# A change to a kernel

A Trainium2 kernel in Tile. Each change is traced through the code before it is run; then its result is given, and at the end why.

## The inputs

From the reference program:

~~~python
kernel_name = 'mk_conv_preact_d2_conv_nchw96_fb47f2'
~~~

The reference program's inputs, by name, type and shape:

~~~text
x: float32 [8, 96, 128, 128]
L0_conv_W_is: float32 [384, 96, 1, 3]
L0_conv_b_is: float32 [384]
L0_conv_W_ss: float32 [384, 96, 3]
L0_conv_b_ss: float32 [384]
L1_conv_dec_filters: float32 [384, 1, 6, 6]
L1_conv_rec_w: float32 [96, 4, 6, 6]
L1_conv_ln_w: float32 [96]
L1_conv_ln_b: float32 [96]
L1_conv_se_w1: float32 [18, 288]
L1_conv_se_b1: float32 [18]
L1_conv_se_w2: float32 [288, 18]
L1_conv_se_b2: float32 [288]
L1_conv_in_proj_w: float32 [384, 96]
L1_conv_conv_w: float32 [192, 1, 3, 3]
L1_conv_conv_b: float32 [192]
L1_conv_x_proj_w: float32 [4, 38, 192]
L1_conv_dt_w: float32 [4, 192, 6]
L1_conv_dt_b: float32 [4, 192]
L1_conv_A_logs: float32 [768, 16]
L1_conv_Ds: float32 [768]
L1_conv_out_norm_w: float32 [192]
L1_conv_out_norm_b: float32 [192]
L1_conv_out_proj_w: float32 [96, 192]
~~~

## The kernel

This version passes the check below. Parts that the changes do not touch are left out, as marked.

~~~python
from contextlib import ExitStack
import concourse.bass as bass
import concourse.tile as tile
from concourse import mybir
from concourse._compat import with_exitstack
F32 = mybir.dt.float32
AF = mybir.ActivationFunctionType
ALU = mybir.AluOpType
AX = mybir.AxisListType
PSUM = bass.MemoryType.PSUM
DRAM = bass.MemoryType.DRAM
B, C, H, W = 8, 96, 128, 128
H2, W2 = H // 2, W // 2
L = H2 * W2
DI = 192
NS = 16
NG = 3
RB = 4
# ... lines 19 to 21 left out
CH = 512
NCHK = L // CH
GN = 2
NSHORT = 12
# ... lines 26 to 48 left out
def forward_kernel(ctx: ExitStack, tc: tile.TileContext, i, out):
# ... lines 50 to 70 left out
    with ExitStack() as s:
        wp = s.enter_context(tc.tile_pool(name="l0w", bufs=1))
        blk = s.enter_context(tc.tile_pool(name="l0blk", bufs=2))
# ... lines 74 to 82 left out
        def place(lanes, chunk, src):
            for m in range(3):
                nc.sync.dma_start(wq[lanes, chunk, m, 0:96], src[:, m, :])
                nc.sync.dma_start(wq[lanes, chunk, m, 96:128], src[:, 3, 32 * m:32 * m + 32])
# ... lines 87 to 105 left out
        for k in range(NBLK):
            xb = blk.tile([128, B, RB * W], F32, name="xb")
# ... lines 108 to 112 left out
        with tc.tile_pool(name="gn0ps", bufs=2, space=PSUM) as ps:
# ... lines 114 to 126 left out
        ps = s.enter_context(tc.tile_pool(name="l0ps", bufs=2, space=PSUM))
        for k in range(NBLK):
            rows = slice(k * RB, (k + 1) * RB)
            xb = blk.tile([128, B, RB * W], F32, name="xb")
# ... lines 131 to 144 left out
            for r in range(RB):
                hn = hk[:, r + 1] if r + 1 < RB else hx[(k + 1) % 2][:, 0]
                for hf in range(2):
# ... lines 148 to 170 left out
                    nc.gpsimd.tensor_add(x1b[:, bs, r * W:(r + 1) * W], xb[0:96, bs, r * W:(r + 1) * W], hv)
            for b in range(B):
                nc.vector.bn_stats(st1[:, b, k, :], x1b[:, b, :])
            for r in range(RB):
                at = [((r + 2) % 4, k + (r + 2) // 4)]
                if k == 0 and r in (1, 2):
                    at.append((2 - r, 0))
                if k == NBLK - 1 and r in (1, 2):
                    at.append((4 - r, NBLK))
                for q, t in at:
                    for g in range(GW):
                        nc.sync.dma_start(x1dst[g, q, :, :, t, :], x1b[16 * g:16 * g + 16, :, r * W:(r + 1) * W])
        sc1 = wp.tile([C, B], F32, name="sc1")
        bi1 = wp.tile([C, B], F32, name="bi1")
        with tc.tile_pool(name="gn1ps", bufs=2, space=PSUM) as pn:
            group_norm_affine(nc, wp, pn, gmat, eps, st1, sc1, bi1, "g1")
            rep = wq[0:C, 0:2].rearrange("p a m k -> p (a m) k")
            for g in range(GW):
                nc.vector.tensor_copy(rep[:, g, :].rearrange("p (k c) -> p k c", c=16),
                                      rep3[:, g // 2, 16 * (g % 2):16 * (g % 2) + 16].unsqueeze(1).to_broadcast([C, 8, 16]))
                for src, dst in ((sc1, scr), (bi1, bir)):
                    pr = pn.tile([128, B], F32, name="pr", tag="gn_ps")
                    nc.tensor.matmul(pr, rep[:, g, :], src, start=True, stop=True)
                    nc.vector.tensor_copy(dst[:, g, :], pr)
    with ExitStack() as s:
        wp = s.enter_context(tc.tile_pool(name="bw", bufs=1))
# ... lines 197 to 207 left out
        with tc.tile_pool(name="setup", bufs=1) as su, tc.tile_pool(name="setps", bufs=1, space=PSUM) as sps:
            cm = su.tile([C, 2, 2], F32, name="cm")
            nc.vector.tensor_reduce(cm, cen, AX.X, ALU.add)
            nc.vector.tensor_scalar_mul(cm, cm, -1.0 / C)
            nc.vector.tensor_tensor(cen, cen, cm.unsqueeze(3).to_broadcast([C, 2, 2, C]), ALU.add)
# ... lines 213 to 225 left out
            for px in range(2):
                for q in range(4):
                    for hf in range(2):
                        nc.sync.dma_start(
                            wl[64 * px + 16 * q:64 * px + 16 * q + 16, hf].rearrange("p g y x f -> p (g y x f)"),
                            i["dec"][64 * px + 32 * (q % 2) + 16 * hf:64 * px + 32 * (q % 2) + 16 * hf + 16, :])
            nc.vector.memset(w8, 0.0)
            for px in range(2):
                for p2 in range(2):
                    ln = slice(64 * px + 32 * p2, 64 * px + 32 * p2 + 32)
# ... lines 236 to 242 left out
            nc.sync.dma_start(zrow, ww[:, 0, 0:W2])
# ... lines 244 to 252 left out
            for oy in range(2):
                ln = slice(64 * oy, 64 * oy + 64)
                for p2 in range(2):
                    for ty in range(2):
                        y = 2 * ty + oy - p2
                        if 0 <= y <= 2:
                            for hf in range(2):
                                for px in range(2):
                                    nc.vector.tensor_copy(w8[ln, :, hf, ty, :, 4 * px + 2 * p2:4 * px + 2 * p2 + 2],
                                                          wl[ln, hf, :, y, :, 2 * px:2 * px + 2])
# ... lines 263 to 284 left out
        sg = s.enter_context(tc.tile_pool(name="bsg", bufs=NSHORT))
        io = s.enter_context(tc.tile_pool(name="bio", bufs=2))
        bcp = s.enter_context(tc.tile_pool(name="bbc", bufs=6))
        sp = s.enter_context(tc.tile_pool(name="bs", bufs=2))
        psh = s.enter_context(tc.tile_pool(name="bpsh", bufs=2, space=PSUM))
        psy = s.enter_context(tc.tile_pool(name="bpsy", bufs=1, space=PSUM))
        ps = s.enter_context(tc.tile_pool(name="bps", bufs=3, space=PSUM))
        def short(name):
            return sg.tile([128, 512], F32, name=name, tag="short")
        xw = wp.tile([128, 2, 2, 128], F32, name="xw")
        nc.vector.memset(xw, 0.0)
        for odr in range(2):
            bc0, dt0 = (0, 64) if odr == 0 else (64, 0)
            for kk in range(2):
                k = odr + 2 * kk
                for part_i, (d0, m) in enumerate(((0, 128), (128, 64))):
                    for t in range(2):
                        for j in range(GN):
                            nc.sync.dma_start(
                                xw[0:m, odr, part_i, bc0 + 32 * kk + GN * t + j:bc0 + 32 * kk + 32:2 * GN],
                                i["xprojT"][d0:d0 + m, k, 6 + NS * t + j:6 + NS * t + NS:GN])
                    nc.sync.dma_start(xw[0:m, odr, part_i, dt0 + 32 * kk:dt0 + 32 * kk + 6],
                                      i["xprojT"][d0:d0 + m, k, 0:6])
# ... lines 308 to 329 left out
        parts = ((0, 128), (128, 64))
        on = wp.tile([128, 128], F32, name="on")
        nc.vector.memset(on, 1.0 / DI)
        ceny = wp.tile([128, 2, DI], F32, name="ceny")
        nc.vector.memset(ceny, 0.0)
        for part_i, (d0, m) in enumerate(parts):
            nc.sync.dma_start(ceny[0:m, part_i, d0:d0 + m], i["ident"][0:m, 0:m])
        nc.vector.tensor_scalar_add(ceny, ceny, -1.0 / DI)
        nc.sync.dma_start(ceny[64:128, 1, :], ceny[0:64, 1, :])
        cend = wp.tile([128, 2, DI], F32, name="cend")
# ... lines 340 to 346 stand in the diff
            nc.vector.tensor_reduce(dsum[0:m, part_i:part_i + 1], dsk[0:m, part_i, :], AX.X, ALU.add)
# ... lines 348 to 356 stand in the diff
        b1 = wp.tile([18, 1], F32, name="b1")
        nc.sync.dma_start(b1, i["se_b1"])
        w2 = wp.tile([18, GW, 128], F32, name="w2")
        nc.vector.memset(w2, 0.0)
        b2n = wp.tile([128, GW], F32, name="b2n")
        nc.vector.memset(b2n, 1e4)
        for oy in range(2):
            for f in range(3):
                for hf in range(2):
                    ch = slice(32 * f + 16 * hf, 32 * f + 16 * hf + 16)
# ... lines 367 to 369 left out
        nc.vector.tensor_scalar_mul(w1, w1, 1.0 / L)
        nc.vector.tensor_scalar_mul(b2n, b2n, -1.0)
        xps = [wp.tile([C + 1, 18, W2 + 2], F32, name=f"xp{t}") for t in range(2)]
        for t in xps:
            nc.vector.memset(t, 0.0)
            nc.vector.memset(t[C:C + 1, :, 1:W2 + 1], 1.0)
        turn_u = wp.tile([128, W2, TURN], F32, name="turn_u")
# ... lines 377 to 383 left out
        def pin():
            traced = tc.nc.cur_bb.bb.instructions
            for ins in traced[seen[0]:]:
                prev = pinned.get(ins.engine)
                if prev is not None:
# ... lines 389 to 392 left out
        class Job:
            def __init__(self, due, gen, after=(), take=(), give=(), urgent=0, slot=-1):
                self.slot = slot
                self.due, self.rank, self.gen, self.after = due, due - urgent, gen, list(after)
                self.take, self.give = take, give
                self.started, self.done, self.at = False, False, 0
            def advance(self, now):
                self.at = now
                self.next = next(self.gen, None)
                if self.next is None:
# ... lines 403 to 409 stand in the diff
            return all(free[r] >= names.count(r) for r in names)
        def write(left, engines):
            moved = True
            able = [job for job in jobs if job.started or
                    job.due <= now[0] and job.slot <= at_slot[0] and all(a.done and a.at < now[0] for a in job.after)]
            while moved:
                moved = False
                for job in able:
                    if job.done:
                        continue
                    if not job.started:
                        if not takes(job.take):
                            continue
                        for r in job.take:
                            free[r] -= 1
                        job.started = True
                        job.advance(now[0] - 99)
                        job.at = now[0] - 99
                    while not job.done:
                        eng, us, wait, take, give = job.next
                        if eng not in engines or now[0] < job.at + (wait if wait < 3 else 2 * wait) or not takes(take):
# ... lines 431 to 434 left out
                        for r in take:
                            free[r] -= 1
                        held = give
                        job.advance(now[0])
                        for r in held:
                            free[r] += 1
                        moved = True
                    if job.done:
                        jobs.remove(job)
        def add(due, gen, after=(), take=(), give=(), urgent=0, slot=-1):
            job = Job(due, gen, after, take, give, urgent, slot)
            jobs.append(job)
            jobs.sort(key=lambda j: j.rank)
            return job
        EARLY, LATE = ("SP", "PE", "ACT"), ("DVE", "POOL")
        BANK, SHORT, NONE = ("bank",), ("short",), ()
        def hasten(job):
            if not job.done and job.rank > -1e9:
                job.due, job.rank = min(job.due, now[0]), -1e9
                for a in job.after:
                    hasten(a)
        def drain(until):
            for job in until:
                hasten(job)
            jobs.sort(key=lambda j: j.rank)
            while not all(j.done for j in until):
                big = dict(SP=1e9, PE=1e9, ACT=1e9, DVE=1e9, POOL=1e9)
                write(dict(big), EARLY)
                write(dict(big), LATE)
                now[0] += 1
                pin()
        def analysis(b, begin, end):
            part = io.tile([96, GW, H2 // 16], F32, name="part")
            llss, us, made, was = {}, {}, {}, {}
            NJ = H2 // 16
            def due(j, o=0.0):
                return begin + (end - begin) * (j + o) / (NJ + 1)
            def bands(j, g):
                yield "SP", 0, 0, NONE, NONE
                if g % 3 == 0:
                    llss[j, g // 3] = short("lls")
                lls = llss[j, g // 3]
                wa = io.tile([128, 6, 128], F32, name="wa")
                nc.sync.dma_start(wa.rearrange("p t c -> p (t c)"), wa_d[:, 6 * 128 * g:6 * 128 * g + 6 * 128])
                raw = io.tile([128, 9, W], F32, name="raw")
                for px in range(2):
                    nc.sync.dma_start(raw[64 * px:64 * px + 64],
                                      x1_d[b, g, :, :, 8 * j:8 * j + 9, :].rearrange("q c t w -> (q c) t w"))
                for px in range(2):
                    yield "ACT", 1.15, (3 if px == 0 else 0), (("ph",) if px == 0 else NONE), (("raw",) if px else NONE)
                    if px == 0:
                        ph = io.tile([128, 9, W2 + 2], F32, name="ph")
                    p = slice(64 * px, 64 * px + 64)
                    nc.scalar.activation(ph[p, :, 1:W2 + 1], raw[p, :, px::2], AF.Identity,
                                         scale=scr[p, g, b:b + 1], bias=bir[p, g, b:b + 1])
                    a, z = (2, W2) if px == 0 else (1, W2 - 1)
                    nc.scalar.copy(ph[p, :, 0:W2 + 2:W2 + 1], ph[p, :, a:z + 1:z - a])
                for ty in range(2):
                    for tx in range(3):
                        yield "PE", 0.87, (1 if ty == tx == 0 else 0), (BANK if ty == tx == 0 else NONE), NONE
                        if ty == tx == 0:
                            pd = ps.tile([128, 8, W2], F32, name="pd", tag="mm")
                        nc.tensor.matmul(pd, wa[:, 3 * ty + tx, :], ph[:, ty:ty + 8, tx:tx + W2],
                                         start=(ty == tx == 0), stop=(ty == 1 and tx == 2))
                yield "ACT", 0.75, 2, NONE, NONE
                pdf = pd.rearrange("p r w -> p (r w)")
                his = short("his")
                nc.scalar.activation(his[0:96], pdf[0:96], AF.Copy, accum_out=part[:, g, j:j + 1])
                yield "ACT", 0.9, 0, NONE, BANK + ("ph", "wa")
                nc.scalar.copy(lls[32 * (g % 3):32 * (g % 3) + 32], pdf[96:128])
                nc.scalar.dma_start(hi_d[b][g, :, 512 * j:512 * j + 512], his[0:96])
            def norm(j, oy):
                yield "PE", 1.72, 1, BANK, NONE
                pm = ps.tile([C, 512], F32, name="pm", tag="mm")
# ... lines 509 to 511 left out
                sq = short("sq")
                nc.scalar.activation(sq[0:C], pm, AF.Square)
                yield "DVE", 0.68, 2, NONE, BANK
                xc = short("xc")
                nc.vector.tensor_copy(xc[0:C], pm)
                yield "PE", 0.86, 1, BANK, NONE
                pv = ps.tile([C, 512], F32, name="pv", tag="mm")
# ... lines 519 to 522 left out
                yield "DVE", 0.8, 2, NONE, BANK
                xp, other = xps[j % 2], xps[(j + 1) % 2]
                x3, v3 = (t.rearrange("p (r w) -> p r w", w=W2) for t in (xc[0:C], pv))
                nc.vector.tensor_mul(xp[0:C, 1 + oy:17 + oy:2, 1:W2 + 1], x3, v3)
                r, k, inside = (0, 0, j > 0) if oy == 0 else (17, 7, j < NJ - 1)
                nc.gpsimd.memset(xp[C:C + 1, r, 1:W2 + 1], 1.0 if inside else 0.0)
                if inside:
                    nc.vector.tensor_mul(other[0:C, 17 - r, 1:W2 + 1], x3[:, k], v3[:, k])
                else:
                    nc.gpsimd.memset(xp[0:C, r, :], 0.0)
            def silu(pre, name):
                yield "ACT", 0.62, 2, NONE, NONE
                e = short("e")
# ... lines 536 to 539 left out
                yield "DVE", 0.68, 2, NONE, BANK
                made[name] = short(name)
                nc.vector.tensor_mul(made[name], pre, e)
            def project(j, part_i):
                d0, m = parts[part_i]
                xp, r = xps[j // 2 % 2], j % 2 * 8
                pc = None
                for tap in range(9):
                    yield "PE", 0.87, (1 if tap == 0 else 0), (BANK if tap == 0 else NONE), NONE
                    if tap == 0:
                        pc = ps.tile([128, 8, W2], F32, name="pc", tag="mm")
                    ty, tx = divmod(tap, 3)
                    nc.tensor.matmul(pc, wc[:, tap, d0:d0 + 128], xp[:, r + ty:r + ty + 8, tx:tx + W2],
                                     start=(tap == 0), stop=(tap == 8))
                yield from silu(pc.rearrange("p r w -> p (r w)"), f"u{j}{part_i}")
                u = made[f"u{j}{part_i}"]
                yield "ACT", 1.45, 2, NONE, NONE
                hl = 8 * j % TURN
                turn = (turn_u if part_i == 0 else turn_r)[0:m, :, hl:hl + 8]
                nc.scalar.copy(turn.rearrange("p w h -> p h w"), u[0:m].rearrange("p (h w) -> p h w", w=W2))
                nc.scalar.dma_start(u_d[b][0, d0:d0 + m, 512 * j:512 * j + 512], u[0:m])
                if part_i == 1:
                    yield "SP", 0, 0, NONE, NONE
                    nc.sync.dma_start(sz_d[b][128:192, 512 * j:512 * j + 512], u[64:128])
            def gate(j):
                yield "PE", 0.86, 1, BANK, NONE
                pz = ps.tile([128, 8, W2], F32, name="pz", tag="mm")
                r = j % 2 * 8
                nc.tensor.matmul(pz, winT, xps[j // 2 % 2][:, r + 1:r + 9, 1:W2 + 1], start=True, stop=True)
# ... lines 569 to 571 left out
            def x_proj(odr, rhs, at):
                bp, dp = (slice(0, 64), slice(64, 128)) if odr == 0 else (slice(64, 128), slice(0, 64))
                yield "PE", 1.72, 1, BANK, NONE
                px = ps.tile([128, 512], F32, name="px", tag="mm")
                for part_i, (d0, m) in enumerate(parts):
                    nc.tensor.matmul(px, xw[0:m, odr, part_i, :], rhs[part_i], start=(part_i == 0), stop=(part_i == 1))
                yield "ACT", 0.68, 2, NONE, BANK
                bcs = short("bcs")
                nc.scalar.activation(bcs, px, AF.Identity, bias=onecol[:, odr:odr + 1])
                yield "ACT", 1.0, 0, NONE, NONE
                for dst, src in ((bc_d[b][odr], bcs[bp.start:bp.start + 32]),
                                 (bc_d[b][odr + 2], bcs[bp.start + 32:bp.start + 64]),
                                 (dt_d[b][dp], bcs[dp])):
                    nc.scalar.dma_start(at(dst), src if odr == 0 else src.rearrange("p (w h) -> p w h", h=TURN))
# ... lines 586 to 601 left out
            def attention():
                yield "DVE", 0.15, 2, NONE, NONE
                pooled = io.tile([96, GW], F32, name="pooled")
                nc.vector.tensor_reduce(pooled, part, AX.X, ALU.add)
                yield "PE", 0.9, 1, BANK, NONE
                p1 = ps.tile([18, 1], F32, name="p1", tag="mm")
                for g in range(GW):
                    nc.tensor.matmul(p1, w1[:, g, :], pooled[:, g:g + 1], start=(g == 0), stop=(g == GW - 1))
                yield "ACT", 0.25, 2, NONE, BANK
                hs = io.tile([18, 1], F32, name="hs")
                nc.scalar.activation(hs, p1, AF.Relu, bias=b1)
                for g in range(GW):
                    yield "PE", 0.2, 1, BANK, NONE
                    p2 = ps.tile([128, 1], F32, name="p2", tag="mm")
                    nc.tensor.matmul(p2, w2[:, g, :], hs, start=True, stop=True)
                    yield "ACT", 0.7, 2, NONE, BANK
                    at = attn[:, g, b:b + 1]
                    nc.scalar.activation(at, p2, AF.Exp, scale=-1.0, bias=b2n[:, g:g + 1])
                    nc.scalar.activation(at, at, AF.Ln, bias=1.0)
                    nc.scalar.activation(at, at, AF.Exp, scale=-1.0)
            def put(at, gen, **more):
                return add(at, gen, urgent=60, **more)
            ends, last_bands = [], []
            normed, rows, old = {}, {}, []
            def conv(j):
                nonlocal old
                at = lambda o: due(j // 2 + 1, 0.5 * (j % 2) + 0.5 * o + 0.25)
                first = list(old)
                seen = [*normed[j // 2], *(normed[j // 2 + 1] if j % 2 and j // 2 + 1 < NJ else [])]
                pr = [put(at(0.3 * q), project(j, q), after=[*seen, *first], take=SHORT * 2, give=SHORT)
                      for q in range(2)]
                gt = put(at(0.2), gate(j), after=normed[j // 2], take=SHORT * 2, give=SHORT * 2)
                rd = put(at(0.6), rows_done(j), after=pr, take=SHORT, give=SHORT * 3)
                rows[j] = [*pr, gt]
                ends.extend([*pr, gt, rd])
                if j % 2:
                    group = [*rows[j - 1], *rows[j]]
                    td = put(at(0.62), turned(j // 2), after=group)
                    cl = [put(at(0.65 + 0.1 * c), columns(j // 2, c), after=group, take=SHORT, give=SHORT)
# ... lines 641 to 643 left out
            for j in range(NJ):
                bd = []
                for g in range(GW):
                    bd.append(put(due(j, 0.16 * g), bands(j, g), after=[bd[g - g % 3]] if g % 3 else [],
                                  take=SHORT * (1 if g % 3 else 2) + ("raw", "wa"), give=SHORT))
                last_bands.extend(bd)
                before = [t for k in (2 * j - 4, 2 * j - 3) for t in rows.get(k, ())]
                n0 = put(due(j + 1), norm(j, 0), after=[*bd, *before, *(normed[j - 1] if j else [])],
                         take=SHORT * 2, give=SHORT * 2)
                n1 = put(due(j + 1, 0.05), norm(j, 1), after=[*bd, *before, n0, *rows.get(2 * j - 2, ())], take=SHORT * 2, give=SHORT * 4)
                normed[j] = [n0, n1]
                if j > 0:
                    conv(2 * j - 1)
# ... lines 657 to 667 stand in the diff
                    nc.scalar.activation(wgs[g][:, t:t + 3], wgs[g][:, t:t + 3], AF.Copy, scale=attn[:, g, b:b + 1])
# ... lines 669 to 675 stand in the diff
                    nc.sync.dma_start(ph[:, 0, :], zrow)
                if j == H2 // 16 - 1:
                    nc.sync.dma_start(ph[:, 8, :], zrow)
                for oy in range(2):
                    m0, m1 = max(8 * j - 1 + oy, 0), min(8 * j + 8 + oy, H2 // 2)
                    t = m0 - (8 * j - 1 + oy)
                    p = 64 * oy
# ... lines 683 to 705 stand in the diff
                for q in range(4):
# ... lines 707 to 719 stand in the diff
                y, t, u, z = (short(n) for n in ("yo", "to", "uo", "zo"))
                for tile_o, src in ((y, y_d[b][0]), (t, y_d[b][1]), (u, u_d[b][0]), (z, sz_d[b])):
                    nc.sync.dma_start(tile_o, src[0:128, o])
                yt, uz = short("yt"), short("uz")
                for tile_o, lower, upper in ((yt, y_d[b][0], y_d[b][1]), (uz, u_d[b][0], sz_d[b])):
                    nc.sync.dma_start(tile_o[0:64], lower[128:192, o])
                    nc.sync.dma_start(tile_o[64:128], upper[128:192, o])
                terms = ((0, 128, ceny, y), (0, 128, ceny, t), (0, 128, cend, u), (1, 128, ceny, yt), (1, 64, cend, uz))
                sq, g, zs = (t, yt), (u, y), (z, uz[64:128])
                pf = [None, None]
                for part_i, (d0, m) in enumerate(parts):
                    for n, (k_i, k, weights, rhs) in enumerate(terms):
                        yield "PE", 0.86, (3 if part_i == n == 0 else 0), (BANK if n == 0 else NONE), NONE
                        if n == 0:
                            pf[part_i] = ps.tile([m, 512], F32, name="pf", tag="mm")
                        nc.tensor.matmul(pf[part_i], weights[0:k, k_i, d0:d0 + m], rhs[0:k],
                                         start=(n == 0), stop=(n == len(terms) - 1))
                for part_i, (d0, m) in enumerate(parts):
                    yield "ACT", 0.6, (2 if part_i == 0 else 0), NONE, NONE
                    nc.scalar.activation(sq[part_i][0:m], pf[part_i], AF.Square)
                for part_i, (d0, m) in enumerate(parts):
                    yield "DVE", 0.68, (2 if part_i == 0 else 0), NONE, BANK
                    nc.vector.tensor_mul(g[part_i][0:m], pf[part_i], zs[part_i][0:m])
                yield "PE", 1.72, 1, BANK, NONE
                pv = ps.tile([C, 512], F32, name="pv", tag="mm")
                for part_i, (d0, m) in enumerate(parts):
                    nc.tensor.matmul(pv, on[0:m, 0:C], sq[part_i][0:m], start=(part_i == 0), stop=(part_i == 1))
                yield "ACT", 1.3, 2, NONE, BANK
# ... lines 748 to 750 left out
                yield "PE", 1.72, 0, BANK, NONE
                po = ps.tile([C, 512], F32, name="po", tag="mm")
                for part_i, (d0, m) in enumerate(parts):
                    nc.tensor.matmul(po, wow[0:m, part_i, 0, :], g[part_i][0:m],
                                     start=(part_i == 0), stop=(part_i == 1))
                yield "DVE", 0.68, 2, NONE, BANK
                nc.vector.tensor_mul(lo[0:C], po, rs[0:C])
                yield "PE", 1.72, 1, BANK, NONE
                pq = ps.tile([C, 512], F32, name="pq", tag="mm")
                for part_i, (d0, m) in enumerate(parts):
                    nc.tensor.matmul(pq, wow[128 - m:128, part_i, 1, :], zs[part_i],
                                     start=(part_i == 0), stop=(part_i == 1))
                yield "DVE", 0.68, 2, NONE, BANK
                nc.vector.tensor_add(lo[0:C], pq, lo[0:C])
                yield "SP", 0, 2, NONE, NONE
# ... lines 766 to 772 stand in the diff
        chunks = [(b, p, c) for b in range(B) for p, c in order]
        PASS = NS // GN // 2
        SLOTS = 6 * PASS
        IMAGE = (2 * SLOTS - 6) * len(order)
        total = SLOTS * len(chunks)
        NBLOCKS = 2 * PASS * len(chunks)
        def place(s):
            ci, slot = divmod(s, SLOTS)
            r, q, k = slot // (3 * PASS), slot // PASS % 3, slot % PASS
            return ci, r, q, 2 * PASS * ci + PASS * r + k, GN * (PASS * r + k)
        def edges(ci):
            return (0, CH - 1) if chunks[ci][1] == 0 else (CH - 1, 0)
# ... lines 785 to 789 left out
        def load_dt(ci):
            b, p, c = chunks[ci]
            yield "SP", 0, 0, NONE, NONE
            dts[ci] = sp.tile([128, CH], F32, name="dt", bufs=1)
            nc.sync.dma_start(dts[ci], dt_d[b][:, c * CH:(c + 1) * CH])
        def softplus(ci, q):
            b, p, c = chunks[ci]
            cs = slice(c * CH, (c + 1) * CH)
            yield "SP", 0, 0, NONE, NONE
            du = sp.tile([128, CH], F32, name="du", bufs=5)
# ... lines 800 to 802 left out
            yield "PE", 0.86, 4, BANK, (("dt",) if q == 2 else NONE)
            pt = ps.tile([128, CH], F32, name="pt", tag="mm")
            nc.tensor.matmul(pt, dw[:, p, q, :], dts[ci], start=True, stop=True)
            yield "ACT", 0.62, 2, NONE, NONE
            dl = sp.tile([128, CH], F32, name="dl", bufs=5)
            nc.scalar.activation(dl, pt, AF.Abs)
            yield "ACT", 1.24, 0, NONE, NONE
            nc.scalar.activation(dl, dl, AF.Exp, scale=-1.0)
            nc.scalar.activation(dl, dl, AF.Ln, bias=1.0)
            yield "DVE", 0.68, 2, NONE, BANK
            nc.vector.scalar_tensor_tensor(dl, pt, 0.0, dl, ALU.max, ALU.add)
            yield "POOL", 1.28, 2, NONE, NONE
            nc.gpsimd.tensor_mul(du, du, dl)
            inputs[ci, q] = [dl, du, None]
        def border(ci, q):
# ... lines 818 to 820 left out
            dl = inputs[ci, q][0]
            if not is_first(ci):
                ac = inputs[ci, q][2] = sp.tile([128, NS], F32, name="ac", bufs=6)
                nc.scalar.activation(ac, av[:, p, q, :], AF.Exp, scale=dl[:, e0:e0 + 1])
# ... lines 825 to 827 left out
            nc.gpsimd.memset(dl[:, e0:e0 + 1], 1e30)
        ready = {}
        def prepare(ci, q, after=()):
            start = {0: 3, 1: 8, 2: 2 * PASS * 2 + 1}[q] + SLOTS * (ci - 1)
            sf = add(now0[0] + halves(start), softplus(ci, q), [*after, dt_job[ci]], take=("dl",), urgent=1000)
            at = SLOTS * (ci - 1) + 3 * PASS + PASS * (q + 1) + 1
            ready[ci, q] = add(now0[0], border(ci, q), [sf], urgent=1500, slot=at if ci else -1)
        bcts, xbs, das, pys, sums, parts_y = {}, {}, {}, {}, {}, {}
        def load_bc(k, cols):
            if k < NBLOCKS:
# ... lines 838 to 844 stand in the diff
                                      bc_d[b][2 * p + h0, n0:n0 + GN, c * CH:c * CH + CH].unsqueeze(0)
                                      .to_broadcast([64, GN, CH]))
        def product(s):
            if s < total:
                ci, r, q, k, n0 = place(s)
                if not ready[ci, q].done:
                    drain([ready[ci, q]])
                dl, du, ac = inputs[ci, q]
                xb = xbs[s] = sp.tile([128, GN, CH], F32, name="xb", bufs=6)
                nc.gpsimd.tensor_mul(xb, du.unsqueeze(1).to_broadcast([128, GN, CH]), bcts[k, 0])
                if ac is not None:
                    e0 = edges(ci)[0]
                    nc.gpsimd.tensor_add(xb[:, :, e0], xb[:, :, e0], ac[:, n0:n0 + GN])
        def decay(s, j):
            if s < total:
                ci, r, q, k, n0 = place(s)
                p = chunks[ci][1]
                if j == 0:
                    das[s] = psh.tile([128, GN, CH], F32, name="da")
                nc.scalar.activation(das[s][:, j], inputs[ci, q][0], AF.Exp, scale=av[:, p, q, n0 + j:n0 + j + 1])
        def by_pool(s):
            return s % PASS == 0
        def halves(s):
            return 2 * s - (s + PASS - 1) // PASS
        def scan(s):
            st = 1 if chunks[s // SLOTS][1] == 0 else -1
            da, xb, h = (t.rearrange("p j l -> p (j l)")[:, ::st]
                         for t in (das[s], xbs[s], xbs[s] if by_pool(s) else das[s]))
            nc.vector.tensor_tensor_scan(h, da, xb, 0.0, ALU.mult, ALU.add)
        def add_up(s):
# ... lines 875 to 877 left out
            ci, r, q, k, n0 = place(s)
            key = ci, r, q
            start = key not in pys
            if start:
                pys[key] = psy.tile([128, CH], F32, name="py")
            for j in range(GN):
                for t in range(CH // 128):
                    nc.tensor.matmul(pys[key][:, 128 * t:128 * t + 128], hc[:, j, 128 * t:128 * t + 128],
                                     ident, is_transpose=True, skip_group_check=True,
                                     start=(start and j == 0 and t == 0),
                                     stop=(s % PASS == PASS - 1 and j == GN - 1 and t == CH // 128 - 1))
            if r == 1 and s % PASS == PASS - 2:
                for y in parts_y.pop((ci, q)):
                    nc.tensor.matmul(pys[key], ident, y, start=False, stop=False, skip_group_check=True)
                if chunks[ci][1] == 1:
                    free["yf"] += 1
        stored, back, quarter, turns, flushed, ys = {}, {}, [], [], [], []
        def y_store(b, c, q, y):
            yield "ACT", 0.34, 0, NONE, NONE
            nc.scalar.dma_start(yf_d[b][:, q, c * CH:(c + 1) * CH], y)
        def y_out(b, c, q, y):
            yield "PE", 0.7, 1, BANK, NONE
            pt = ps.tile([128, CH], F32, name="pt", tag="mm")
            for t in range(CH // 128):
                nc.tensor.matmul(pt[:, 128 * t:128 * t + 128], y[:, 128 * t:128 * t + 128], ident,
                                 is_transpose=True, skip_group_check=True, start=(t == 0),
                                 stop=(t == CH // 128 - 1))
            yield "ACT", 0.92, 2, NONE, NONE
            nc.scalar.copy(y[0:64], pt[0:64])
            nc.scalar.dma_start(y_d[b][0, 64 * q:64 * q + 64, c * CH:(c + 1) * CH], y[0:64])
            yield "ACT", 1.05, 0, NONE, BANK
            turn = (turn_y[64:128], turn_r[64:128], turn_y[0:64])[q]
            wl = CH // H2 * c % TURN
            nc.scalar.copy(turn[:, :, wl:wl + CH // H2].rearrange("d h w -> d w h"),
                           pt[64:128].rearrange("p (w h) -> p w h", h=H2))
        def flush(b, c):
            yield "ACT", 0.68, 2, NONE, NONE
            w0 = CH // H2 * c
            dst = y_d[b][1].rearrange("d (h w) -> d h w", w=W2)[:, :, w0:w0 + TURN]
# ... lines 917 to 920 left out
        def forward_sum(ci, b, c, q):
            yield "SP", 0, 0, NONE, NONE
            yf = sp.tile([128, CH], F32, name="yf")
            nc.sync.dma_start(yf, yf_d[b][:, q, c * CH:(c + 1) * CH])
            parts_y.setdefault((ci, q), []).append(yf)
        def evacuate(s):
            ci, r, q, _, _ = place(s)
            b, p, c = chunks[ci]
            py = pys.pop((ci, r, q))
            if r == 0:
                y = sp.tile([128, CH], F32, name="half", bufs=3)
                nc.scalar.copy(y, py)
                parts_y.setdefault((ci, q), []).append(y)
                return
            users = [y for y in ys[-2:-1] if not y.done]
            if users:
                drain(users)
            y = sp.tile([128, CH], F32, name="y", bufs=2)
            nc.scalar.copy(y, py)
            if p == 0:
                stored[b, c, q] = add(now[0], y_store(b, c, q, y), urgent=2000)
                ys.append(stored[b, c, q])
                return
            quarter.append(add(now[0], y_out(b, c, q, y), after=flushed[-1:], urgent=2000))
            turns.append(quarter[-1])
            ys.append(quarter[-1])
            if q == 2 and c * CH // H2 % TURN == 0:
                flushed.append(add(now[0], flush(b, c), after=list(quarter), urgent=2000))
                turns.append(flushed[-1])
                quarter.clear()
        now0, dt_job = [0], {}
        ends, att = analysis(0, 0, 0)
        dt_job[0] = add(0, load_dt(0), ends, take=("dt",), urgent=1000)
        for q in range(3):
            prepare(0, q, ends)
            hasten(ready[0, q])
        drain([*ends, att, *(ready[0, q] for q in range(3))])
        analysed = {0: (ends, att)}
# ... lines 959 to 964 stand in the diff
            decay(0, j)
        left = {}
        def background(**full):
            for eng, us in full.items():
                left[eng] = us + min(left.get(eng, 0), 0)
            write(left, EARLY)
            write(left, LATE)
            now[0] += 1
        for s in range(total):
            at_slot[0] = s
            ci, r, q, kb, n0 = place(s)
            b, p, c = chunks[ci]
            if by_pool(s - 3):
                add_up(s - 3)
            if not by_pool(s - 1):
                add_up(s - 1)
            if s and not by_pool(s - 1) and not is_last((s - 1) // SLOTS):
                pc, _, pq, _, pn = place(s - 1)
                nc.scalar.copy(carries[chunks[pc][0], chunks[pc][1]][:, pq, pn:pn + GN], das[s - 1][:, :, edges(pc)[1]])
# ... lines 984 to 991 stand in the diff
                    if b > 0:
                        outs = output(b - 1, now[0] + 4, now[0] + 0.25 * IMAGE, turns)
                        synthesis(b - 1, now[0] + 0.2 * IMAGE, now[0] + 0.97 * IMAGE, [*outs, analysed[b - 1][1]])
                    turns = []
                    if b + 1 < B:
                        analysed[b + 1] = analysis(b + 1, now[0] + 4, now[0] + 0.71 * IMAGE)
                if is_first(ci):
                    carries[b, p] = sp.tile([128, 3, NS], F32, name="carry")
                if ci + 1 < len(chunks):
                    after = analysed[b + 1][0] if step + 1 == len(order) else []
                    now0[0] = now[0] - halves(s)
# ... lines 1003 to 1012 stand in the diff
            background(SP=1e9, PE=1.1, ACT=0.9, DVE=0.7, POOL=1.3)
            scan(s)
            product(s + 3)
            xb = xbs.pop(s)
            if not pool:
                background(SP=1e9, PE=1.1, ACT=0.9, DVE=0.7, POOL=1.3)
                hc = sums[s] = sp.tile([128, GN, CH], F32, name="hc")
                nc.vector.tensor_mul(hc, das[s], bcts[kb, 1])
            else:
                made = s, xb
            if by_pool(s - 1):
                sp1, xb = made
                pc, _, pq, pk, pn = place(sp1)
                if not is_last(pc):
                    nc.gpsimd.tensor_copy(carries[chunks[pc][0], chunks[pc][1]][:, pq, pn:pn + GN], xb[:, :, edges(pc)[1]])
                nc.gpsimd.tensor_mul(xb, xb, bcts[pk, 1])
                sums[sp1] = xb
# ... lines 1030 to 1043 stand in the diff
    p = {k[8:]: v for k, v in a.items() if k.startswith("L1_conv_")}
    forder = [1, 2, 3, 0]
    lay = {"x": a["x"]}
    lay["wis"] = a["L0_conv_W_is"][:, :, 0, :2].reshape(3, 4, 32, C, 2).transpose(3, 4, 1, 0, 2).reshape(C, 2, 4, C)
    lay["wss"] = a["L0_conv_W_ss"].reshape(3, 4, 32, C, 3).transpose(3, 4, 1, 0, 2).reshape(C, 3, 4, C)
    lay["b_is"] = a["L0_conv_b_is"].reshape(3, 4, 32).transpose(0, 2, 1).reshape(C, 4)
    lay["b_ss"] = a["L0_conv_b_ss"].reshape(3, 4, 32).transpose(0, 2, 1).reshape(C, 4)
    lay["dec"] = (p["dec_filters"].reshape(NG, 32, 4, 3, 2, 3, 2)[:, :, forder]
                  .transpose(6, 4, 1, 0, 3, 5, 2).reshape(128, 27 * 4))
    lay["rec"] = (p["rec_w"].reshape(NG, 32, 4, 3, 2, 3, 2)[:, :, forder][:, :, :, :, ::-1, :, ::-1]
# ... lines 1054 to 1070 left out
    lay["woutT"] = p["out_proj_w"].T
# ... lines 1072 to 1082 left out
def kernel(**inputs):
# ... lines 1084 to 1087 left out
    aps = {k: nc.dram_tensor(f"in_{k}", v.shape, mybir.dt.from_np(v.dtype), kind="ExternalInput").ap()
           for k, v in arrays.items()}
    out = nc.dram_tensor("out_0", (B, C, H, W), F32, kind="ExternalOutput").ap()
# ... lines 1091 to 1094 left out
~~~

## The check

Each version is built for the chip and then run in the instruction-level simulator with its race detector on. The run must end, and the outputs must be finite and agree with the reference within bounds. A version can fail by a data race, a semaphore race, a deadlock, NaN or inf, wrong values, a read of memory that it has not written, or a refusal by the build. The simulator fills memory that was never written with NaN and refuses most reads of bytes that still belong to an earlier tile. Tile gives a tile its slot at its first write; tiles of one tag take their slots in the order in which the code first writes them, while other ready work may be reordered; a deadlock over slots is found when the kernel is built.

## Change 1, to the kernel above

~~~diff
--- before.py
+++ after.py
@@ -340,7 +340,6 @@
         dsk = wp.tile([128, 2, 4], F32, name="dsk")
         dsum = wp.tile([128, 2], F32, name="dsum")
         onw = wp.tile([128, 2, 2], F32, name="onw")
-        wo = wp.tile([128, 2, C], F32, name="wo")
         wow = wp.tile([128, 2, 2, C], F32, name="wow")
         for part_i, (d0, m) in enumerate(parts):
             nc.sync.dma_start(dsk[0:m, part_i, :], i["DsT"][d0:d0 + m, :])
@@ -348,9 +347,9 @@
             nc.vector.tensor_scalar_mul(cend[0:m, part_i, :], ceny[0:m, part_i, :], dsum[0:m, part_i:part_i + 1])
             nc.sync.dma_start(onw[0:m, part_i, 0:1], i["out_norm_w"][d0:d0 + m, :])
             nc.sync.dma_start(onw[0:m, part_i, 1:2], i["out_norm_b"][d0:d0 + m, :])
-            nc.sync.dma_start(wo[0:m, part_i, :], i["woutT"][d0:d0 + m, :])
             for j in range(2):
-                nc.vector.tensor_scalar_mul(wow[0:m, part_i, j, :], wo[0:m, part_i, :],
+                nc.sync.dma_start(wow[0:m, part_i, j, :], i["woutT"][d0:d0 + m, :])
+                nc.vector.tensor_scalar_mul(wow[0:m, part_i, j, :], wow[0:m, part_i, j, :],
                                             onw[0:m, part_i, j:j + 1])
         nc.sync.dma_start(wow[64:128, 1, 1, :], wow[0:64, 1, 1, :])
         w1 = wp.tile([96, GW, 18], F32, name="w1")
@@ -403,7 +402,7 @@
                     self.done = True
                     for r in self.give:
                         free[r] += 1
-        free = dict(bank=3, short=NSHORT, raw=2, ph=2, wa=2, yf=2, dl=5, dt=1)
+        free = dict(scan_raw=5, scan_ph=4, wide=2, bank=3, short=NSHORT, raw=2, ph=2, wa=2, yf=2, dl=5, dt=1)
         jobs = []
         now, at_slot = [0], [-1]
         def takes(names):
@@ -657,11 +656,18 @@
                 conv(2 * j)
             conv(2 * NJ - 1)
             return ends, put(due(NJ), attention(), after=last_bands)
-        def synthesis(b, begin, end, after):
-            wgs = {}
+        def synthesis(b, begin, end, after, rows=None):
+            wgs, last = {}, rows is not None
+            def io_tile(shape, name, other):
+                if not last:
+                    return io.tile(shape, F32, name=name, bufs=1 if name == "wg" else 2)
+                n = shape[1] * shape[2]
+                t = sp.tile([128, GN, CH], F32, name="xb", bufs=6) if other == "xb" else \
+                    bcp.tile([128, GN, CH], F32, name=other, bufs=5 if other == "bt" else 6)
+                return t.rearrange("p j l -> p (j l)")[:, 0:n].rearrange("p (r w) -> p r w", w=shape[2])
             def weights(g):
                 yield "SP", 0, 0, NONE, NONE
-                wgs[g] = io.tile([128, 6, 128], F32, name="wg")
+                wgs[g] = io_tile([128, 6, 128], "wg", "ct")
                 nc.sync.dma_start(wgs[g].rearrange("p t c -> p (t c)"), wr_d[:, 6 * 128 * g:6 * 128 * g + 6 * 128])
                 for t in range(0, 6, 3):
                     yield "ACT", 0.61, (4 if t == 0 else 0), NONE, NONE
@@ -669,7 +675,7 @@
             def block(g, j):
                 cs = slice(16 * g, 16 * g + 16)
                 yield "SP", 0, 0, NONE, NONE
-                ph = (io.tile([128, 9, W2 + 2], F32, name="ph").rearrange("p r w -> p (r w)")
+                ph = (io_tile([128, 9, W2 + 2], "ph", "bt").rearrange("p r w -> p (r w)")
                       [:, 0:9 * W2].rearrange("p (r w) -> p r w", w=W2))
                 llv = ll_d[b][cs].rearrange("c (m two w) -> c m two w", two=2, w=W2)
                 if j == 0:
@@ -683,23 +689,24 @@
                     nc.sync.dma_start(ph[p:p + 48, t:t + m1 - m0].rearrange("p r w -> p (r w)"),
                                       hi_d[b][g, 48 - 48 * oy:96 - 48 * oy, m0 * W2:m1 * W2])
                     nc.sync.dma_start(ph[p + 48:p + 64, t:t + m1 - m0], llv[:, m0:m1, 1 - oy, :])
-                xr = io.tile([128, 9, W], F32, name="raw")[0:64, 0:8]
+                xr = io_tile([128, 9 if not last else 8, W], "raw", "xb")[0:64, 0:8]
                 for k in range(2):
                     nc.sync.dma_start(xr[32 * k:32 * k + 32], x1_d[b, g, 2 - 2 * k:4 - 2 * k, :, 8 * j + k:8 * j + k + 8, :]
                                       .rearrange("q c t w -> (q c) t w"))
-                pd = None
+                pd, bank = None, ("wide",) if last and j % 2 else BANK
                 for k, ty in enumerate((0, 1)):
                     for tx in (1, 0, 2):
                         first = k == 0 and tx == 1
-                        yield "PE", 0.87, (3 if first else 0), (BANK if first else NONE), NONE
+                        yield "PE", 0.87, (3 if first else 0), (bank if first else NONE), NONE
                         if first:
-                            pd = ps.tile([128, 8, W2], F32, name="pd", tag="mm")
+                            pd = ps.tile([128, 8, W2], F32, name="pd", tag="mm") if bank == BANK else \
+                                psh.tile([128, GN, CH], F32, name="da")[:, 0].rearrange("p (r w) -> p r w", w=W2)
                         c0, c1 = max(1 - tx, 0), min(W2 + 1 - tx, W2)
                         nc.tensor.matmul(pd[:, :, c0:c1], wgs[g][:, 3 * ty + tx, :],
                                          ph[:, ty:ty + 8, c0 + tx - 1:c1 + tx - 1],
                                          start=(k == 0 and tx == 1), stop=(k == 1 and tx == 2))
                 for px in range(2):
-                    yield "DVE", 0.68, (1 if px == 0 else 0), NONE, (BANK + ("ph",) if px else NONE)
+                    yield "DVE", 0.68, (1 if px == 0 else 0), NONE, (bank + held[1:] if px else NONE)
                     v = xr[:, :, px::2]
                     nc.vector.tensor_add(v, v, pd[64 * px:64 * px + 64])
                 yield "SP", 0, 2, NONE, NONE
@@ -707,13 +714,16 @@
                     nc.sync.dma_start(out[b][cs, 32 * j + q:32 * j + 32:4, :], xr[16 * q:16 * q + 16])
             nb = H2 // 16
             done, wt = [], {}
+            held = ("scan_raw", "scan_ph") if last else ("raw", "ph")
             for g in range(GW):
                 at = lambda j: begin + (end - begin) * (nb * g + j) / (nb * GW)
-                wt[g] = add(at(-2), weights(g), after=[*after, *(done[-2 * nb:-nb] if g > 1 else [])])
+                wt[g] = add(at(-2), weights(g), after=[*after, *(done[-5 * nb:-4 * nb] if last else done[-nb:])])
                 for j in range(nb):
-                    done.append(add(at(j), block(g, j), after=[*after, wt[g]], take=("raw", "ph"), give=("raw",)))
+                    done.append(add(at(j), block(g, j), after=[*after, wt[g], *(rows[max(2 * j - 1, 0):2 * j + 3] if last else [])],
+                                    take=held, give=held[:1]))
             return done
         def output(b, begin, end, after):
+            last = b == B - 1
             def block(j):
                 o = slice(512 * j, 512 * j + 512)
                 yield "SP", 0, 0, NONE, NONE
@@ -766,7 +776,7 @@
                 nc.sync.dma_start(ll_d[b][:, o], lo[0:C])
             done = []
             for j in range(L // 512):
-                done.append(add(begin + (end - begin) * j / (L // 512), block(j), after=[*after, *done[-1:]], urgent=300,
+                done.append(add(begin + (end - begin) * j / (L // 512), block(j), after=[*after, *(done[-2:-1] if last else done[-1:])], urgent=300,
                                 take=SHORT * 6, give=SHORT * 6))
             return done
         order = [(p, c) for p in range(2) for c in (range(NCHK) if p == 0 else reversed(range(NCHK)))]
@@ -838,7 +848,7 @@
                 (b, p, c), n0 = chunks[k // (2 * PASS)], GN * (k % (2 * PASS))
                 if not all(j.done for j in analysed[b][0]):
                     drain(analysed[b][0])
-                t = bcts[k, cols] = bcp.tile([128, GN, CH], F32, name="bt" if cols == 0 else "ct", bufs=5)
+                t = bcts[k, cols] = bcp.tile([128, GN, CH], F32, name="bt" if cols == 0 else "ct", bufs=5 + cols)
                 n0 = 2 * n0 + GN * cols
                 for h0 in range(2):
                     nc.sync.dma_start(t[64 * h0:64 * h0 + 64],
@@ -959,6 +969,7 @@
         for k in range(5):
             load_bc(k, 0)
             load_bc(k, 1)
+        load_bc(5, 1)
         for s in range(3):
             product(s)
         for j in range(GN):
@@ -984,8 +995,8 @@
             das.pop(s - 1, None)
             for j in range(GN):
                 decay(s + 1, j)
-            if s and s % PASS == 0:
-                evacuate(s - 1)
+            if s > PASS and s % PASS == 1:
+                evacuate(s - 2)
             slot, step = s % SLOTS, ci % len(order)
             if slot == 0:
                 if step == 0:
@@ -1003,10 +1014,10 @@
                     dt_job[ci + 1] = add(now[0], load_dt(ci + 1), after, take=("dt",), urgent=1000)
                     for t in range(3):
                         prepare(ci + 1, t, after)
-                if p == 1:
-                    back[ci] = [add(now[0] + 2 * (8 + PASS * t), forward_sum(ci, b, c, t), after=[stored[b, c, t]],
-                                    take=("yf",), urgent=1000)
-                                for t in range(3)]
+            if slot == 2 and p == 1:
+                back[ci] = [add(now[0] + 2 * (6 + PASS * t), forward_sum(ci, b, c, t), after=[stored[b, c, t]],
+                                take=("yf",), urgent=1000)
+                            for t in range(3)]
             if p == 1 and r == 1 and slot % PASS == 0 and not back[ci][q].done:
                 drain([back[ci][q]])
             pool = by_pool(s)
@@ -1030,14 +1041,14 @@
             if place(s + 2)[2] == 2:
                 load_bc(place(s + 2)[3] + 5, 0)
             if s > 1 and place(s - 2)[2] == 2:
-                load_bc(place(s - 2)[3] + 5, 1)
+                load_bc(place(s - 2)[3] + 6, 1)
             if r == 1 and slot % PASS == PASS - 1:
                 free["dl"] += 1
             pin()
         add_up(total - 1)
         evacuate(total - 1)
         outs = output(B - 1, now[0], now[0], turns)
-        drain(synthesis(B - 1, now[0], now[0], [*outs, analysed[B - 1][1]]))
+        drain(synthesis(B - 1, now[0], now[0], [analysed[B - 1][1]], outs))
 def _layouts(inp):
     import numpy as np
     a = {k: np.asarray(v) for k, v in inp.items()}
~~~

### Trace

1. The diff, in order.
- `wo` (tag `wo`, pool `bw`) goes. `woutT` is loaded straight into `wow[0:m, part_i, j, :]`, which is scaled in place.
- `free` gains `scan_raw=5, scan_ph=4, wide=2`.
- `synthesis` gains `rows`. For the last image `io_tile` takes slots of tags `xb`, `bt`, `ct`, and odd blocks take PSUM tag `da`. Otherwise `wg` drops to `bufs=1`.
- `held` and the `after` lists of weights and blocks change.
- `output` for the last image waits on `done[-2:-1]`.
- `ct` goes from 5 to 6 buffers, with `load_bc(5, 1)` in the prologue and `+ 6` in the loop.
- `evacuate(s - 1)` at `s % PASS == 0` becomes `evacuate(s - 2)` at `s % PASS == 1`.
- `back[ci]` moves from slot 0 to slot 2.
- The tail passes `outs` as `rows`.

2. `wow`. The DMA writes [m, 96] and the VectorE multiply reads and writes the same SBUF range with a [m, 1] scalar from `onw`, loaded just above. Then `wow[64:128,1,1]` is copied from `wow[0:64,1,1]`, scaled by then. Each j has its own load, so j=1 is not scaled twice. Closed by the load standing inside `for j`.

3. Space. `wo` frees 2·96·4 = 768 B per partition. `wg` frees 6·128·4 = 3072 B. The sixth `ct` costs 2·512·4 = 4096 B. Net growth is 256 B, which is small; the total cannot be formed.

4. `ct` count. The prologue writes ct 0 to 5. When `place(s-2)[2] == 2` the load for k+6 goes out, and for that s the block k has no later `cols=1` user: at s-2 = 11, the last slot of r=0, the product has already been written, and block loads follow the readers. `if k < NBLOCKS` guards the end.

5. Last-image tiles. Does each view fit in 2·512 = 1024 elements? `wg` 6·128 = 768, `ph` 9·66 = 594, `raw` 8·128 = 1024: yes. The `xb` tag has 6 slots against 5 tokens, and `bt` has 5 against 4. `wg` on `ct` has 6 slots for six groups. `da` has 2 slots against `wide=2`, and `[:, 0]` is 512 fp32, one 2 KiB bank, legal for one matmul. The token return `bank + held[1:]` gives `("wide", "scan_ph")` or `("bank", "scan_ph")`, matching what was taken.

6. `wg` with one buffer for other images: `done[-nb:]` makes weights(g) wait for all eight blocks of group g-1. Last image: `done[-40:-32]` is empty for g ≤ 4 and is group 0 for g = 5. Closed.

7. `rows[max(2j-1,0):2j+3]`. Block j reads `ll_d` rows from 16j-1 to about 16j+16. An output block covers 8 rows, so blocks 2j-1 to 2j+2 cover 16j-8 to 16j+23. Closed. Two output blocks in flight need 12 shorts, and `NSHORT` is 12.

8. `evacuate` and the single `py` slot. PASS is 4 and SLOTS is 24. At s=4 `add_up(3)` ends the first group. At s=5 neither `add_up` branch fires (by_pool(4) is true, by_pool(2) is false) and `evacuate(3)` runs. At s=6 `add_up(5)` opens the next `py`. So the bank is read before it is reused. Last trips: s=total-3 evacuates total-5, and the tail evacuates total-1. Closed.

9. Consumers of what `evacuate` records. `stored[b,7,2]` is set at slot 1 of the first p=1 chunk, and `back[ci]` is built at slot 2, after it. The first test of `back[ci][q]` is at slot 12. Closed.

10. Another consumer is `turns`. At slot 0, step 0, with b > 0, `output(b - 1, now[0] + 4, ..., turns)` takes the list and then `turns = []`. Does the list hold every store of image b-1? The last chunk of b-1 is p=1, c=0, and its group q=2 ends at slot 23. Formerly `evacuate(s - 1)` ran at this same slot 0, above the block. Now `evacuate(s - 2)` runs at slot 1. So the last `y_out` (channels 128:192 of `y_d[b-1][0]`, c=0) and the `flush(b-1, 0)` (`q == 2` and 0 % TURN == 0) are appended to the next image's list. Nothing makes output(b-1) wait for them.

11. Does timing hide it? Let T be `now[0]` at slot 0. That slot is a pool slot, so one background brings T+1. At slot 1 `y_out` is added due T+1 with `urgent=2000`. Its PE step is at T+1 at the earliest and ACT with wait 2 at T+3 (0.92 against a budget of at most 0.9). If a spent budget holds back a step, as the unseen lines 431-434 presumably arrange, the second ACT step is at T+4, where the job is done. `flush` needs `a.at < now[0]`, hence T+5. Output block 0 is due at T+4, its `after` jobs are done, analysis of image b has been drained by `load_bc` so the six shorts should be free, and its first step is SP with budget 1e9. It issues `nc.sync.dma_start(tile_o, src[0:128, o])` at T+4.

12. Could a drain close the gap? `ready[ci, 1]`, used by `product` at slot 1, was scheduled for slot 21 of the previous chunk. The `users` drain at slot 1 covers only `ys[-2:-1]`, the q=0 job. Neither completes the flush.

13. Effect. Block 0 reads `y_d[b-1][1]` for h 0..7 and all w, while columns w 0..TURN-1 are written only by the later `flush`. The read precedes the write in program order, so tracking orders the write after the read and no race is left. `y_d[b]` is indexed by image, so those DRAM bytes hold no value yet, which means NaN in the simulator. Their path runs through `terms` (`ceny` with `t` and `yt`), a matmul over the channels, then `lo`, `ll_d` and `out[b-1]`. The allocation of `y_d` is left out; storage reused across images would give stale finite values instead for the images after image 0.

14. Ranking. The lost dependency of step 10 is certain from the printed lines. Its one-tick outcome rests on the job timings of step 11. The memory, tag and bank changes closed. The forecast is a failure by NaN from the unflushed columns, first met at b=1, slot 2, with wrong values as the alternative.

Verdict before the run: it produces NaN or inf (chance of passing: 14 in 100).

### Result

The version produced NaN or inf.

~~~text
NonfiniteError: y_d0_116 has 16384 nan elements, 25%
~~~

## Trying a fix

Step 10 found it: `evacuate(s - 2)` now follows the hand-over of `turns`. The message fits: `y_d0_116` is image 0's `y_d`, and 16384 of a 128 x 512 read is 25%, likely 16 of 64 columns per row, left by the late `flush`. The hand-over must move to slot 1.

~~~diff
--- before.py
+++ after.py
@@ -999,10 +999,11 @@
                 evacuate(s - 2)
             slot, step = s % SLOTS, ci % len(order)
+            if slot == 1 and step == 0:
+                if b > 0:
+                    outs = output(b - 1, now[0] + 4, now[0] + 0.25 * IMAGE, turns)
+                    synthesis(b - 1, now[0] + 0.2 * IMAGE, now[0] + 0.97 * IMAGE, [*outs, analysed[b - 1][1]])
+                turns = []
             if slot == 0:
                 if step == 0:
-                    if b > 0:
-                        outs = output(b - 1, now[0] + 4, now[0] + 0.25 * IMAGE, turns)
-                        synthesis(b - 1, now[0] + 0.2 * IMAGE, now[0] + 0.97 * IMAGE, [*outs, analysed[b - 1][1]])
-                    turns = []
                     if b + 1 < B:
                         analysed[b + 1] = analysis(b + 1, now[0] + 4, now[0] + 0.71 * IMAGE)
~~~

At slot 1 `evacuate(s - 2)` stands above the hand-over, so the last `y_out` and `flush` are in `turns` when `output` copies it, and neither leaks into the next list. Output and synthesis fall due a tick or so later, without new tiles or tokens. The remaining risk is a fault in the last image's borrowed tags, which the NaN may have hidden; steps 5 to 9 hold. Chance of passing: 87 in 100.

The patched version passed the check.

The pass confirms that `turns` must be handed over after `evacuate(s - 2)`. The patch cures the fault; the patched version was not run on a chip. The forecast's "steps 5 to 9 hold" is too wide: `nb` is 4, so step 6's "all eight blocks" is false. The 16 columns guess at `TURN`, which is left out. No other place needs mending.

## Why change 1 failed

Rule, from the code: through `after`, a job waits only for the jobs that the list held when the job was made (`list(after)` copies it). Before the change, `evacuate` stood above the hand-over in the same slot 0, and that protected these lines. A chip would be harmed too, by the code: the load takes whatever DRAM held before the flush.

The trace in hindsight. The forecast before the first run was right. Step 10 decided it by finding that the last `y_out` and `flush` miss the list; step 13 named the strip. Step 6 is false in "all eight blocks of group g-1" and "`done[-40:-32]`": `nb = H2 // 16` is 4, so there are four blocks and the slice is `done[-20:-16]`, empty up to g = 4 and group 0 at g = 5. Its conclusion survives. Step 11 rested on left-out lines 431-434 and on free shorts; the result settles its doubt that the read comes first. Step 13's doubt over reused `y_d` storage is settled as well, since the message names `y_d0_116`, image 0's own `y_d`. The tick T+4 is not shown by the message. The pass of the patched version shows no second fault behind the first.

To carry over. When a change delays the step that appends jobs to a dependency list, check every place that takes or resets the list, at the wrap into the next image, and confirm that the last append still comes before it.
